# A change to a kernel

A Trainium2 kernel in raw Bass. Each change is traced through the code before it is run; then its result is given, and at the end why.

## The inputs

From the reference program:

~~~python
kernel_name = 'mk_perceiver_d1_seqx_r8_d314b1'
~~~

The reference program's inputs, by name, type and shape:

~~~text
x: float32 [16, 32, 512]
ctx_4096: float32 [16, 512, 512]
L0_xattn_x1_scale: float32 [1]
L0_xattn_x1_zp: float32 [1]
L0_xattn_x2_scale: float32 [1]
L0_xattn_x2_zp: float32 [1]
L0_attn_wq: float32 [512, 512]
L0_attn_bq: float32 [512]
L0_attn_wk: float32 [512, 512]
L0_attn_bk: float32 [512]
L0_attn_wv: float32 [512, 512]
L0_attn_bv: float32 [512]
L0_attn_wl: float32 [512, 512]
L0_attn_bl: float32 [512]
L0_ffn_A_w: float32 [512, 512]
L0_ffn_B_w: float32 [512, 512]
L0_ffn_Wq_w: float32 [16, 512]
L0_ffn_keys: float32 [64, 16]
~~~

## The kernel

This version passes the check below. Parts that the changes do not touch are left out, as marked.

~~~python
from contextlib import ExitStack
import concourse.bass as bass
from concourse import mybir
ALU = mybir.AluOpType
ACT = mybir.ActivationFunctionType
AX_X = mybir.AxisListType.X
F32 = mybir.dt.float32
BF16 = mybir.dt.bfloat16
U8 = mybir.dt.uint8
P = 128
Q = 32
LN_EPS = 1e-5
CENTER = 128.0
NEG = -3.0e38
S = Q // 2
SCALING = 2.0
# ... lines 17 to 19 left out
def view(ap, offset, dims):
    return bass.AP(ap.tensor, ap.offset + offset, [ap.ap[0]] + dims)
def build(nc, x, ctx, quant_in, biases_in, wqT, wkT, wvT, aT, bT, wrT, keysT, out):
    NB, L, D = x.shape
    TILES = NB * L // P
    BPT = P // L
    KC = D // P
    E, RD = keysT.shape[1], keysT.shape[0]
    RANK = aT.shape[1] // E
    H = 32
    HD = D // H
    HALF = KC // 2 * D
    LW = L + 1
    RS = 2 * BPT * LW
    assert L == Q and H == Q and HD == 16 and ctx.shape == (NB, D, D)
    with ExitStack() as stack:
# ... lines 36 to 42 left out
        sem_x_rest_in = sem("x_rest_in")
        sem_scalars_in = sem("scalars_in")
        sem_biases_in = sem("biases_in")
        sem_bias_row = sem("bias_row")
        sem_bias_spread = sem("bias_spread")
        sem_ones_row = sem("ones_row")
# ... lines 49 to 66 left out
        sem_ln1_stats = sem("ln1_stats")
        sem_ln1_mean = sem("ln1_mean")
# ... lines 69 to 74 left out
        sem_q1T_ready = sem("q1T_ready")
# ... lines 76 to 84 left out
        sem_ln2_mean = sem("ln2_mean")
        sem_ln2_eps = sem("ln2_eps")
        sem_ln2_rstd = sem("ln2_rstd")
        sem_h2_ready = sem("h2_ready")
        sem_h2_transposed = sem("h2_transposed")
        sem_h2T_ready = sem("h2T_ready")
# ... lines 91 to 93 left out
        sem_q_biased = sem("q_biased")
        sem_ctx_bf_pool = sem("ctx_bf_pool")
        sem_k_biased = sem("k_biased")
        sem_v_biased = sem("v_biased")
        sem_qT_ready = sem("qT_ready")
        sem_kT_ready = sem("kT_ready")
# ... lines 100 to 117 left out
        sem_h3T_ready = sem("h3T_ready")
# ... lines 119 to 128 left out
        sem_gate_ready = sem("gate_ready")
        sem_gate_sum = sem("gate_sum")
        sem_gate_recip = sem("gate_recip")
        sem_z_done = sem("z_done")
        sem_z_gated = sem("z_gated")
        sem_zg_transposed = sem("zg_transposed")
        sem_zgT_ready = sem("zgT_ready")
        sem_out_done = sem("out_done")
        sem_y_ready = sem("y_ready")
# ... lines 138 to 141 left out
        wq, wk, wv, wa, wb = (sb(n, [P, KC, D]) for n in ("wq", "wk", "wv", "wa", "wb"))
        wr = sb("wr", [P, KC, RD])
        keys = sb("keys", [RD, E])
        biases = sb("biases", [P, 3, D])
        bias_row = sb("bias_row", [1, 3 * D])
        ones_row = sb("ones_row", [1, P])
        ident = sb("ident", [P, P])
# ... lines 149 to 156 left out
        x_sb = sb("x_sb", [P, TILES, D])
# ... lines 158 to 163 left out
        cbf = sb("cbf", [P, BF_SLOTS, KC, D], BF16)
# ... lines 165 to 172 left out
        h2 = sb("h2", [P, D])
        h2T = sb("h2T", [P, KC, P])
        q_sb, k_sb = (sb(n, [P, D + HD]) for n in ("q_sb", "k_sb"))
        v_sb = sb("v_sb", [P, D])
        qT, kT, eT = (sb(n, [P, Q, H]) for n in ("qT", "kT", "eT"))
# ... lines 178 to 182 left out
        attn = sb("attn", [P, D])
        h3 = sb("h3", [P, D])
        h3T = sb("h3T", [P, KC, P])
        router_qT = sb("router_qT", [RD, P])
        r_scores = sb("r_scores", [P, 2, E])
        r_rest = sb("r_rest", [P, E])
        r_top = sb("r_top", [P, 2, 8])
        r_negmax = sb("r_negmax", [P, 1])
        r_exp = sb("r_exp", [P, 2, E])
        gate = sb("gate", [P, E])
        gate_sum = sb("gate_sum", [P, 1])
        gate_recip = sb("gate_recip", [P, 1])
        zg = sb("zg", [P, D])
        zgT = sb("zgT", [P, KC, P])
        q1 = sb("q1", [P, 2, D], BF16)
        h1 = sb("h1", [P, 2, D])
        ps1 = ps("ps1", [P, 2, 512])
        ps_att = ps("ps_att", [P, Q, H])
        ps_a = ps("ps_a", [P, D])
        ps_b = ps("ps_b", [P, D])
# ... lines 203 to 208 stand in the diff
        chunked = lambda w: w.rearrange("(c p) n -> p c n", p=P)
        vector_centres = (2, 3)
        def centred(n):
            by_vector = sum(m <= n for m in vector_centres)
            return (sem_ctx_bf, by_vector) if n in vector_centres else (sem_ctx_bf_pool, n + 1 - by_vector)
        def product_bank(step, tile):
            return (ps_a, ps_b)[(5 * tile + step) % 2]
        block = stack.enter_context(nc.Block())
        @block.sync
        def _(sp):
# ... lines 219 to 226 left out
            def load_x(first, end, landed):
                sp.dma_start(x_sb[:, first:end, :], x_dram[:, first:end, :]).then_inc(landed, 16)
# ... lines 229 to 238 left out
            load_x(2, TILES, sem_x_rest_in)
# ... lines 240 to 243 left out
            sp.dma_start(wa[:, :, :], chunked(aT)).then_inc(sem_a_in, 16)
            sp.dma_start(wb[:, :, :], chunked(bT)).then_inc(sem_b_in, 16)
# ... lines 246 to 256 left out
        def _(pool):
# ... lines 258 to 267 left out
            def rsqrt(norm, t, mean_sem, eps_sem, rstd_sem):
                pool.wait_ge(mean_sem, t + 1)
                nc.gpsimd.tensor_scalar(var_eps[:, norm, t:t + 1], mean_var[:, norm, t, 1:2], LN_EPS, None,
                                        ALU.add).then_inc(eps_sem, 1)
                pool.wait_ge(eps_sem, t + 1)
                nc.gpsimd.tensor_tensor(rstd[:, norm, t:t + 1], var_eps[:, norm, t:t + 1], minus_half[:, :],
                                        ALU.pow).then_inc(rstd_sem, 1)
            def center_ctx(n):
                if n >= NB:
                    return
                pool.wait_ge(sem_ctx_u8, n + 1)
                if n >= BF_SLOTS:
                    pool.wait_ge(sem_stage1_done, n - BF_SLOTS + 1)
                nc.gpsimd.tensor_scalar(cbf[:, n % BF_SLOTS, :, :], cu8[:, n % U8_SLOTS, :], -CENTER, 1.0,
                                        ALU.add, ALU.mult).then_inc(sem_ctx_bf_pool, 1)
            def finish_norm_3(t):
                rsqrt(2, t, sem_ln3_mean, sem_ln3_eps, sem_ln3_rstd)
                pool.wait_ge(sem_ln3_rstd, t + 1)
                nc.gpsimd.tensor_scalar(ln3_shift[:, t:t + 1], mean_var[:, 2, t, 0:1], rstd[:, 2, t:t + 1], -1.0,
                                        ALU.mult, ALU.mult).then_inc(sem_ln3_shift, 1)
            def residual_2(t):
                pool.wait_ge(sem_o_recip, t + 1)
                nc.gpsimd.tensor_tensor(attn[:, :].rearrange("p (h d) -> p h d", d=HD),
                                        oT[:, 0:HD, :].rearrange("p d h -> p h d"),
                                        view(o_recip[:, :], 0, [[1, H], [0, HD]]), ALU.mult).then_inc(sem_o_scaled, 1)
                pool.wait_ge(sem_o_scaled, t + 1)
                nc.gpsimd.tensor_tensor(x_sb[:, t, :], attn[:, :], x_sb[:, t, :], ALU.add).then_inc(sem_x2_ready, 1)
            def finish_norm_2(t):
                rsqrt(1, t, sem_ln2_mean, sem_ln2_eps, sem_ln2_rstd)
                pool.wait_ge(sem_ln2_rstd, t + 1)
                nc.gpsimd.tensor_scalar(ln2_shift[:, t:t + 1], mean_var[:, 1, t, 0:1], rstd[:, 1, t:t + 1], -1.0,
                                        ALU.mult, ALU.mult).then_inc(sem_ln2_shift, 1)
            def finish_norm_1(t):
                rsqrt(0, t, sem_ln1_mean, sem_ln1_eps, sem_ln1_rstd)
            finish_norm_1(0)
            for padded in (q_sb, k_sb):
                nc.gpsimd.memset(padded[:, D:], 0.0).then_inc(sem_q_pad, 1)
            nc.gpsimd.memset(vT[:, :, HD:HD + 1], 1.0).then_inc(sem_v_ones, 1)
            center_ctx(0)
# ... lines 307 to 319 stand in the diff
                if u + 2 < TILES:
                    center_ctx(BPT * (u + 2))
                if u + 1 < TILES:
                    finish_norm_2(u + 1)
                if u + 2 < TILES:
                    center_ctx(BPT * (u + 2) + 1)
                    center_ctx(BPT * (u + 2) + 2)
                    center_ctx(BPT * (u + 2) + 3)
            rsqrt(2, TILES - 1, sem_ln3_mean, sem_ln3_eps, sem_ln3_rstd)
        @block.scalar
        def _(act):
            def quantise_x(t):
                act.wait_ge(sem_ln1_done, t + 1)
                if t == 0:
                    act.wait_ge(sem_recip, 1)
                if t >= 2:
                    act.wait_ge(sem_q1_ready, t - 1)
                nc.scalar.activation(h1_u8[:, t % 2, :], h1[:, t % 2, :], ACT.Identity, bias=sc_in[:, 1:2],
                                     scale=sc_recip[:, 0:1]).then_inc(sem_x_u8, 1)
            def quantise_ctx(n):
# ... lines 340 to 354 left out
            def copy_h2T(t):
                act.wait_ge(sem_h2_transposed, t + 1)
                if t >= 1:
                    act.wait_ge(sem_v_done, t)
                nc.scalar.copy(h2T[:, :, :], ps_t1[:, :]).then_inc(sem_h2T_ready, 1)
            def exp_scores(t, part):
                half = slice(S * part, S * (part + 1))
                act.wait_ge(sem_s_shifted, 2 * t + part + 1)
                nc.scalar.activation(probs[:, half, :], probs[:, half, :], ACT.Exp,
                                     scale=HD ** -0.5).then_inc(sem_s_exp, 1)
            def apply_norm_3(t):
# ... lines 366 to 368 left out
                nc.scalar.activation(h3[:, :], x_sb[:, t, :], ACT.Identity, bias=ln3_shift[:, t:t + 1],
                                     scale=rstd[:, 2, t:t + 1]).then_inc(sem_h3_ready, 1)
            def copy_half(dst, half):
                return nc.scalar.copy(dst[:, KC // 2 * half:KC // 2 * (half + 1), :], ps_t[half][:, 0:D // 2])
            def copy_h3T(t):
                if t >= 1:
                    act.wait_ge(sem_z_done, t)
                for half in range(2):
                    act.wait_ge(sem_h3_transposed, 2 * t + half + 1)
                    copy_half(h3T, half).then_inc(sem_h3T_ready, 1)
            def copy_router_q(t):
# ... lines 380 to 382 left out
                nc.scalar.copy(router_qT[:, :], ps1[0:RD, 0, RS:RS + P]).then_inc(sem_router_q_ready, 1)
            def exp_gates(t):
                act.wait_ge(sem_r_masked, t + 1)
                act.wait_ge(sem_r_negmax, t + 1)
                if t >= 1:
                    act.wait_ge(sem_gate_ready, t)
                nc.scalar.activation(r_exp[:, :, :], r_scores[:, :, :], ACT.Exp,
                                     bias=r_negmax[:, 0:1]).then_inc(sem_r_exp, 1)
            def copy_zgT(t):
                if t >= 1:
                    act.wait_ge(sem_out_done, t)
                for half in range(2):
                    act.wait_ge(sem_zg_transposed, 2 * t + half + 1)
# ... lines 396 to 405 stand in the diff
                nc.scalar.activation(x_sb[:, t, :], x_sb[:, t, :], ACT.Identity, bias=row_term[:, t:t + 1],
                                     scale=1.0).then_inc(sem_x_shifted, 1)
            def apply_norm_2(t):
                act.wait_ge(sem_ln2_shift, t - 1)
                act.wait_ge(sem_h2_transposed, t)
                nc.scalar.activation(h2[:, :], x_sb[:, t, :], ACT.Identity, bias=ln2_shift[:, t:t + 1],
                                     scale=rstd[:, 1, t:t + 1]).then_inc(sem_h2_ready, 1)
            act.dma_start(sc_in[:, :], quant_in.partition_broadcast(P)).then_inc(sem_scalars_in, 16)
            act.dma_start(bias_row[:, :], biases_in.rearrange("(o b) d -> o (b d)", o=1)).then_inc(sem_biases_in, 16)
            quantise_x(0)
# ... lines 416 to 446 stand in the diff
                if u + 2 < TILES:
                    quantise_ctx(BPT * (u + 2))
                copy_router_q(u - 1)
                if u < TILES:
                    exp_scores(u, 0)
                if u + 1 < TILES:
                    apply_norm_2(u + 1)
                if u + 2 < TILES:
                    quantise_ctx(BPT * (u + 2) + 1)
                exp_gates(u - 1)
                if u < TILES:
                    exp_scores(u, 1)
# ... lines 459 to 464 stand in the diff
                    quantise_ctx(BPT * (u + 2) + 3)
        @block.vector
        def _(dve):
            def norm_stats(src, norm, t, stats_sem, mean_sem):
                nc.vector.bn_stats(stats[:, norm, t, :], src).then_inc(stats_sem, 1)
                dve.wait_ge(stats_sem, t + 1)
                nc.vector.bn_aggr(mean_var[:, norm, t, :], stats[:, norm, t, :]).then_inc(mean_sem, 1)
            def norm_apply(dst, src, norm, t, rstd_sem, done_sem):
                dve.wait_ge(rstd_sem, t + 1)
                nc.vector.tensor_scalar(dst, src, mean_var[:, norm, t, 0:1], rstd[:, norm, t:t + 1],
                                        ALU.subtract, ALU.mult).then_inc(done_sem, 1)
            def scalars():
                dve.wait_ge(sem_scalars_in, 16)
                nc.vector.reciprocal(sc_recip[:, :], sc_in[:, :]).then_inc(sem_recip, 1)
                nc.vector.tensor_scalar(sc_off[:, :], sc_in[:, 1:4:2], -1.0, CENTER,
                                        ALU.mult, ALU.add).then_inc(sem_consts, 1)
                nc.vector.tensor_tensor(sc_prod[:, :], sc_in[:, 0:1], sc_in[:, 2:3], ALU.mult).then_inc(sem_consts, 1)
                dve.wait_ge(sem_consts, 2)
                nc.vector.tensor_tensor(sc_row[:, :], sc_off[:, 1:2], sc_prod[:, :], ALU.mult).then_inc(sem_consts, 1)
                nc.vector.tensor_scalar(sc_base[:, :], sc_off[:, 0:1], float(D), None,
                                        ALU.mult).then_inc(sem_consts, 1)
            def center_q1(t):
                dve.wait_ge(sem_x_u8, t + 1)
                if t >= 2:
                    dve.wait_ge(sem_q1_transposed, t - 1)
                nc.vector.tensor_scalar(q1[:, t % 2, :], h1_u8[:, t % 2, :], CENTER, None, ALU.subtract, ALU.add,
                                        accum_out=q1_rowsum[:, t:t + 1]).then_inc(sem_q1_ready, 1)
# ... lines 492 to 498 stand in the diff
                    return
                if n == BPT - 1:
                    dve.wait_ge(sem_half_u8, 1)
                    nc.vector.tensor_scalar(cbf[:, n, 0:KC // 2, :], cu8[:, n, 0:HALF], CENTER, None,
# ... lines 503 to 513 left out
            def finish_product(t):
                dve.wait_ge(sem_stage1_done, BPT * (t + 1))
                ones_col = view(ps1[:, 0, :], L, [[512, 2], [LW, 2 * BPT]])
                nc.vector.tensor_scalar(colsum[:, :].rearrange("p (k g) -> p k g", k=2), ones_col, sc_off[:, 0:1],
                                        None, ALU.mult).then_inc(sem_colsum_scaled, 1)
# ... lines 519 to 521 left out
                for k in range(2):
                    G = 2 * BPT
                    nc.vector.tensor_tensor(
                        y1T[:, 2 * k:2 * k + 2, :].rearrange("p c n -> p (c n)").rearrange("p (g l) -> p g l", l=L),
                        view(ps1[:, k, :], 0, [[LW, G], [1, L]]),
                        view(colsum[:, :], G * k, [[1, G], [0, L]]), ALU.add).then_inc(sem_y1_ready, 1)
            def residual_1(t):
                dve.wait_ge(sem_y1_transposed, t + 1)
                dve.wait_ge(sem_x_shifted, t + 1)
                nc.vector.scalar_tensor_tensor(out=x_sb[:, t, :], in0=ps_t0[:, :], scalar=sc_prod[:, 0:1],
                                               in1=x_sb[:, t, :], op0=ALU.mult, op1=ALU.add).then_inc(sem_x1_ready, 1)
                dve.wait_ge(sem_x1_ready, t + 1)
                norm_stats(x_sb[:, t, :], 1, t, sem_ln2_stats, sem_ln2_mean)
            def norm_2(t):
                if t >= 1:
                    dve.wait_ge(sem_h2_transposed, t)
                norm_apply(h2[:, :], x_sb[:, t, :], 1, t, sem_ln2_rstd, sem_h2_ready)
# ... lines 539 to 546 left out
            def bias_k(t):
                dve.wait_ge(sem_k_done, t + 1)
                if t >= 1:
                    dve.wait_ge(sem_kT_ready, t)
                nc.vector.tensor_tensor(k_sb[:, 0:D], product_bank(1, t)[:, :], biases[:, 1, :],
                                        ALU.add).then_inc(sem_k_biased, 1)
            def bias_v(t):
                dve.wait_ge(sem_v_done, t + 1)
                if t >= 1:
                    dve.wait_ge(sem_vT_ready, t)
                nc.vector.tensor_tensor(v_sb[:, :], product_bank(2, t)[:, :], biases[:, 2, :],
                                        ALU.add).then_inc(sem_v_biased, 1)
            def spread_heads(dst, src, biased, done, t):
                if t == 0:
                    dve.wait_ge(sem_q_pad, 2)
                if t >= 1:
                    dve.wait_ge(sem_scores_done, 2 * t)
                dve.wait_ge(biased, t + 1)
                nc.vector.transpose(dst[:, :, :].rearrange("p i h -> p h i"),
                                    view(src[:, :], 0, [[HD, H], [1, Q]])).then_inc(done, 1)
            def transpose_v(t):
                if t == 0:
                    dve.wait_ge(sem_v_ones, 1)
                if t >= 1:
                    dve.wait_ge(sem_context_done, t)
                dve.wait_ge(sem_v_biased, t + 1)
                nc.vector.transpose(vT[:, :, 0:HD].rearrange("p i d -> p d i"),
                                    v_sb[:, :].rearrange("p (h d) -> p d h", d=HD)).then_inc(sem_vT_ready, 1)
            def softmax_shift(t, part):
                half = slice(S * part, S * (part + 1))
# ... lines 577 to 582 left out
            def transpose_probs(t, part):
                half = slice(S * part, S * (part + 1))
                dve.wait_ge(sem_s_exp, 2 * t + part + 1)
                if t >= 1:
                    dve.wait_ge(sem_context_done, t)
                nc.vector.transpose(eT[:, half, :], probs[:, half, :]).then_inc(sem_eT_ready, 1)
# ... lines 589 to 595 left out
            def residual_2(t):
# ... lines 597 to 601 left out
                nc.vector.tensor_tensor(x_sb[:, t, :], attn[:, :], x_sb[:, t, :], ALU.add).then_inc(sem_x2_ready, 1)
                dve.wait_ge(sem_x2_ready, t + 1)
            def norm_3(t):
                dve.wait_ge(sem_x2_ready, t + 1)
                norm_stats(x_sb[:, t, :], 2, t, sem_ln3_stats, sem_ln3_mean)
            def choose_experts(t):
# ... lines 608 to 610 left out
                nc.vector.tensor_copy(r_scores[:, 0, :], ps1[:, 1, RS:RS + E]).then_inc(sem_r_copied, 1)
# ... lines 612 to 615 left out
                nc.vector.tensor_scalar(r_negmax[:, :], r_top[:, 0, 0:1], -1.0, None,
                                        ALU.mult).then_inc(sem_r_negmax, 1)
# ... lines 618 to 621 left out
            def gates(t):
                dve.wait_ge(sem_r_exp, t + 1)
                nc.vector.tensor_tensor(gate[:, :], r_exp[:, 0, :], r_exp[:, 1, :], ALU.subtract)\
                    .then_inc(sem_gate_ready, 1)
            def sum_gates(t):
                dve.wait_ge(sem_gate_ready, t + 1)
                nc.vector.tensor_reduce(gate_sum[:, :], gate[:, :], AX_X, ALU.add).then_inc(sem_gate_sum, 1)
                dve.wait_ge(sem_gate_sum, t + 1)
                nc.vector.reciprocal(gate_recip[:, :], gate_sum[:, :]).then_inc(sem_gate_recip, 1)
            def gate_z(t):
                dve.wait_ge(sem_gate_ready, t + 1)
                dve.wait_ge(sem_z_done, t + 1)
                if t >= 1:
                    dve.wait_ge(sem_zg_transposed, 2 * t)
                z = product_bank(3, t + 1)
                for half in range(2):
                    experts = slice(E // 2 * half, E // 2 * (half + 1))
                    nc.vector.scalar_tensor_tensor(
                        out=zg[:, :].rearrange("p (e r) -> p e r", e=E)[:, experts],
# ... lines 641 to 646 stand in the diff
                nc.vector.scalar_tensor_tensor(out=x_sb[:, t, :], in0=product_bank(4, t + 1)[:, :],
                                               scalar=gate_recip[:, 0:1], in1=x_sb[:, t, :], op0=ALU.mult,
                                               op1=ALU.add).then_inc(sem_y_ready, 1)
            def last_residual_3():
                t = TILES - 1
                dve.wait_ge(sem_gate_recip, t + 1)
                for half in range(2):
# ... lines 654 to 660 stand in the diff
                if t >= 2:
                    dve.wait_ge(sem_x_u8, t - 1)
                norm_apply(h1[:, t % 2, :], x_sb[:, t, :], 0, t, sem_ln1_rstd, sem_ln1_done)
            def row_sum_term(t):
                dve.wait_ge(sem_q1_ready, t + 1)
                if t == 0:
                    dve.wait_ge(sem_consts, 4)
                nc.vector.tensor_scalar(row_term[:, t:t + 1], q1_rowsum[:, t:t + 1], sc_base[:, 0:1], sc_row[:, 0:1],
                                        ALU.add, ALU.mult).then_inc(sem_row_term, 1)
            scalars()
            dve.wait_ge(sem_x_in, 16)
            norm_stats(x_sb[:, 0, :], 0, 0, sem_ln1_stats, sem_ln1_mean)
            norm_1(0)
            center_q1(0)
            row_sum_term(0)
            copy_q1T(0)
            center_ctx(2)
            center_ctx(3)
# ... lines 679 to 734 stand in the diff
                choose_experts(u - 1)
                if u < TILES - 1:
                    softmax_shift(u, 1)
                    transpose_v(u)
# ... lines 739 to 747 stand in the diff
        def _(pe):
            def transpose_q1(t):
# ... lines 750 to 760 stand in the diff
            def spread_biases():
# ... lines 762 to 770 stand in the diff
                    pe.wait_ge(sem_q1T_ready, t + 1)
                    if t >= 1:
                        pe.wait_ge(sem_y1_ready, 2 * t)
                for b in range(first, end):
                    n = BPT * t + b
                    pe.wait_ge(*centred(n))
                    for m in range(KC):
                        col = (m % 2) * BPT * LW + b * LW
                        for c in range(KC):
                            last = nc.tensor.matmul(ps1[:, m // 2, col:col + LW],
                                                    cbf[:, n % BF_SLOTS, c, m * P:(m + 1) * P],
                                                    q1T[:, t, c, b, :], start=(c == 0), stop=(c == KC - 1))
                    last.then_inc(sem_stage1_done, 1)
            def transpose_y1(t):
                pe.wait_ge(sem_y1_ready, 2 * (t + 1))
                if t == 0:
                    pe.wait_ge(sem_identity, 1)
                    pe.wait_ge(sem_q1T_ready, 1)
                if t == 1:
                    pe.wait_ge(sem_x1_ready, 1)
                if t >= 2:
                    pe.wait_ge(sem_h3T_ready, 2 * (t - 2) + 1)
                for c in range(KC):
                    last = nc.tensor.transpose(ps_t0[:, c * P:(c + 1) * P], y1T[:, c, :], ident[:, :])
# ... lines 795 to 803 stand in the diff
                last.then_inc(sem_h2_transposed, 1)
            def transpose_halves(src, ready, done, t):
                for half in range(2):
                    if ready is sem_z_gated:
                        pe.wait_ge(ready, 2 * t + half + 1)
                    elif half == 0:
                        pe.wait_ge(ready, t + 1)
                    for c in range(KC // 2):
                        channels = slice((KC // 2 * half + c) * P, (KC // 2 * half + c + 1) * P)
                        last = nc.tensor.transpose(ps_t[half][:, c * P:(c + 1) * P], src[:, channels], ident[:, :])
# ... lines 814 to 822 stand in the diff
            def transpose_zg(t):
                pe.wait_ge(sem_x1_ready, min(t + 3, TILES))
                pe.wait_ge(sem_h3T_ready, 2 * (t + 1))
                transpose_halves(zg, sem_z_gated, sem_zg_transposed, t)
            def project(dst, aT, w, done, chunks=range(KC)):
                for c in chunks:
                    last = nc.tensor.matmul(dst[:, :], aT[:, c, :], w[:, c, :], start=(c == 0), stop=(c == KC - 1))
                if c == KC - 1:
                    last.then_inc(done, 1)
            def project_q(t, chunks=range(KC)):
                if chunks[0] == 0:
                    pe.wait_ge(sem_h2T_ready, t + 1)
                    if t == 0:
                        pe.wait_ge(sem_wq_in, 16)
                        pe.wait_ge(sem_bias_spread, 3)
                    if t == 1:
                        pe.wait_ge(sem_k_biased, 1)
                    if t >= 2:
                        pe.wait_ge(sem_z_gated, 2 * (t - 1))
                project(product_bank(0, t), h2T, wq, sem_q_done, chunks)
            def project_k(t):
                if t == 0:
                    pe.wait_ge(sem_wk_in, 16)
                if t == 1:
                    pe.wait_ge(sem_v_biased, 1)
                if t >= 2:
                    pe.wait_ge(sem_y_ready, t - 1)
                project(product_bank(1, t), h2T, wk, sem_k_done)
            def project_v(t, chunks):
                if chunks[0] == 0:
                    if t == 0:
                        pe.wait_ge(sem_wv_in, 16)
                    pe.wait_ge(sem_q_biased, t + 1)
                project(product_bank(2, t), h2T, wv, sem_v_done, chunks)
            def router_q(t):
                if t == 0:
                    pe.wait_ge(sem_router_in, 32)
                for c in range(KC):
                    if c % (KC // 2) == 0:
                        pe.wait_ge(sem_h3T_ready, 2 * t + 2 * c // KC + 1)
                    last = nc.tensor.matmul(ps1[0:RD, 0, RS:RS + P], wr[:, c, :], h3T[:, c, :], start=(c == 0),
                                            stop=(c == KC - 1))
                last.then_inc(sem_router_q_done, 1)
            def router_scores(t):
                pe.wait_ge(sem_router_q_ready, t + 1)
                nc.tensor.matmul(ps1[:, 1, RS:RS + E], router_qT[:, :], keys[:, :], start=True,
                                 stop=True).then_inc(sem_router_done, 1)
            def scores(t, part):
                if part == 0:
                    pe.wait_ge(sem_qT_ready, t + 1)
                    pe.wait_ge(sem_kT_ready, t + 1)
                    if t >= 1:
                        pe.wait_ge(sem_oT_ready, t)
                for i in range(S * part, S * (part + 1)):
                    for j in range(BPT):
                        rows = slice(Q * j, Q * j + HD)
                        last = nc.tensor.matmul(ps_att[Q * j:Q * j + H, i, :], qT[rows, i, :], kT[rows, i, :],
                                                start=True, stop=True)
                last.then_inc(sem_scores_done, 1)
            def context(t, part):
# ... lines 883 to 885 left out
                for i in range(S * part, S * (part + 1)):
                    for j in range(BPT):
                        rows = slice(Q * j, Q * (j + 1))
                        last = nc.tensor.matmul(ps_att[rows, i, 0:HD + 1], eT[rows, i, :], vT[rows, i, :],
                                                start=True, stop=True)
                if part == 1:
                    last.then_inc(sem_context_done, 1)
            def bottleneck(t, chunks):
# ... lines 894 to 903 stand in the diff
                if t == 0:
                    pe.wait_ge(sem_b_in, 16)
                pe.wait_ge(sem_v_biased, t + 2)
# ... lines 907 to 962 stand in the diff
                    bottleneck(u - 1, range(KC))
# ... lines 964 to 969 stand in the diff
                    bottleneck(u - 1, first)
                    context(u, 0)
                    bottleneck(u - 1, second)
# ... lines 973 to 987 stand in the diff
_TRANSPOSED = ["L0_attn_wq", "L0_attn_wk", "L0_attn_wv", "L0_ffn_A_w", "L0_ffn_B_w", "L0_ffn_Wq_w", "L0_ffn_keys"]
def kernel(**inputs):
    import numpy as _np
# ... lines 991 to 997 left out
    laid.append(("biases", _np.stack([_np.asarray(inputs[n]) for n in _BIASES])))
# ... lines 999 to 1007 left out
~~~

## The check

Each version is built for the chip and then run in the instruction-level simulator with its race detector on. The run must end, and the outputs must be finite and agree with the reference within bounds. A version can fail by a data race, a semaphore race, a deadlock, NaN or inf, wrong values, a read of memory that it has not written, or a refusal by the build. The simulator fills memory that was never written with NaN and refuses most reads of bytes that still belong to an earlier tile.

## Change 1, to the kernel above

~~~diff
--- before.py
+++ after.py
@@ -203,6 +203,9 @@
         ps_t0 = ps("ps_t0", [P, 512])
         ps_t1 = ps("ps_t1", [P, 512])
         ps_t = [ps_t0, ps_t1]
+        bias_banks = [ps_a[:, :], ps_b[:, :], ps_att[:, 0:S, :].rearrange("p i h -> p (i h)")]
+        last_z = [ps_att[:, S * half:S * half + S // 2, :].rearrange("p i h -> p (i h)") for half in range(2)]
+        q1_banks = [ps_t0, ps_t1, ps_t0, ps_t0]
         x_dram = x.rearrange("b l d -> (b l) d").rearrange("(t p) d -> p t d", p=P)
         out_dram = out.rearrange("b l d -> (b l) d").rearrange("(t p) d -> p t d", p=P)
         ctx_dram = ctx.rearrange("n (p c) d -> n p (c d)", c=KC)
@@ -307,13 +310,16 @@
             center_ctx(1)
             finish_norm_1(1)
             rsqrt(1, 0, sem_ln2_mean, sem_ln2_eps, sem_ln2_rstd)
+            pool.wait_ge(sem_h2_ready, 1)
             for n in range(BPT, 2 * BPT):
                 center_ctx(n)
+            rsqrt(1, 1, sem_ln2_mean, sem_ln2_eps, sem_ln2_rstd)
+            pool.wait_ge(sem_h2_ready, 2)
+            center_ctx(2 * BPT)
             finish_norm_1(2)
+            for n in range(2 * BPT + 1, 3 * BPT):
+                center_ctx(n)
             finish_norm_1(3)
-            rsqrt(1, 1, sem_ln2_mean, sem_ln2_eps, sem_ln2_rstd)
-            for n in range(2 * BPT, 3 * BPT):
-                center_ctx(n)
             for u in range(1, TILES):
                 residual_2(u - 1)
                 finish_norm_3(u - 1)
@@ -396,10 +402,10 @@
                     copy_half(zgT, half).then_inc(sem_zgT_ready, 1)
             def copy_bias(i):
                 act.wait_ge(sem_bias_row, i + 1)
-                nc.scalar.copy(biases[:, i, :], (ps_a, ps_b)[i % 2][:, :]).then_inc(sem_bias_spread, 1)
+                nc.scalar.copy(biases[:, i, :], bias_banks[i]).then_inc(sem_bias_spread, 1)
             def copy_q1T(t):
                 act.wait_ge(sem_q1_transposed, t + 1)
-                src = ps_t[t % 2][:, 0:D // 2].bitcast(BF16).rearrange("p (c b l) -> p c b l", c=KC, l=L)
+                src = q1_banks[t][:, 0:D // 2].bitcast(BF16).rearrange("p (c b l) -> p c b l", c=KC, l=L)
                 nc.scalar.copy(q1T[:, t, :, :, 0:L], src).then_inc(sem_q1T_ready, 1)
             def shift_x(t):
                 act.wait_ge(sem_row_term, t + 1)
@@ -416,31 +422,27 @@
             for n in range(BPT):
                 quantise_ctx(n)
             shift_x(0)
+            quantise_x(1)
             for i in range(3):
                 copy_bias(i)
             quantise_ctx(BPT)
-            quantise_x(1)
             copy_h2T(0)
-            quantise_ctx(BPT + 1)
             copy_q1T(1)
             shift_x(1)
-            quantise_ctx(BPT + 2)
-            quantise_ctx(BPT + 3)
+            for n in range(BPT + 1, 2 * BPT):
+                quantise_ctx(n)
+            exp_scores(0, 0)
+            quantise_ctx(2 * BPT)
+            copy_h2T(1)
+            exp_scores(0, 1)
+            quantise_ctx(2 * BPT + 1)
             quantise_x(2)
-            quantise_x(3)
-            quantise_ctx(2 * BPT)
-            exp_scores(0, 0)
-            exp_scores(0, 1)
+            quantise_ctx(2 * BPT + 2)
             copy_q1T(2)
             shift_x(2)
-            copy_h2T(1)
-            quantise_ctx(2 * BPT + 1)
-            quantise_ctx(2 * BPT + 2)
             quantise_ctx(2 * BPT + 3)
+            quantise_x(3)
             for u in range(1, TILES + 1):
-                if u == 1:
-                    copy_q1T(3)
-                    shift_x(3)
                 if u < TILES:
                     apply_norm_3(u - 1)
                 copy_h3T(u - 1)
@@ -459,6 +461,9 @@
                 if u + 2 < TILES:
                     quantise_ctx(BPT * (u + 2) + 2)
                 copy_zgT(u - 1)
+                if u == 1:
+                    copy_q1T(3)
+                    shift_x(3)
                 if u + 1 < TILES:
                     copy_h2T(u + 1)
                 if u + 2 < TILES:
@@ -492,7 +497,7 @@
             def copy_q1T(t):
                 dve.wait_ge(sem_q1_transposed, t + 1)
                 dve.wait_ge(sem_ones_q1, 1)
-                src = ps_t[t % 2][:, 0:D // 2].bitcast(BF16).rearrange("p (c b l) -> p c b l", c=KC, l=L)
+                src = q1_banks[t][:, 0:D // 2].bitcast(BF16).rearrange("p (c b l) -> p c b l", c=KC, l=L)
                 nc.vector.tensor_copy(q1T[:, t, :, :, 0:L], src).then_inc(sem_q1T_ready, 1)
             def center_ctx(n):
                 if n >= NB:
@@ -641,6 +646,18 @@
                         in0=z[:, :].rearrange("p (e r) -> p e r", e=E)[:, experts], scalar=SCALING,
                         in1=view(gate[:, :], E // 2 * half, [[1, E // 2], [0, RANK]]), op0=ALU.mult,
                         op1=ALU.mult).then_inc(sem_z_gated, 1)
+            def last_gate_z():
+                t = TILES - 1
+                dve.wait_ge(sem_gate_ready, t + 1)
+                dve.wait_ge(sem_zg_transposed, 2 * t)
+                for half in range(2):
+                    experts = slice(E // 2 * half, E // 2 * (half + 1))
+                    dve.wait_ge(sem_z_done, t + 1 + half)
+                    nc.vector.scalar_tensor_tensor(
+                        out=zg[:, :].rearrange("p (e r) -> p e r", e=E)[:, experts],
+                        in0=last_z[half].rearrange("p (e r) -> p e r", r=RANK), scalar=SCALING,
+                        in1=view(gate[:, :], E // 2 * half, [[1, E // 2], [0, RANK]]), op0=ALU.mult,
+                        op1=ALU.mult).then_inc(sem_z_gated, 1)
             def residual_3(t):
                 dve.wait_ge(sem_out_done, t + 1)
                 dve.wait_ge(sem_gate_recip, t + 1)
@@ -654,7 +671,7 @@
                     columns = slice(D // 2 * half, D // 2 * (half + 1))
                     dve.wait_ge(sem_out_done, t + 1 + half)
                     nc.vector.scalar_tensor_tensor(out=x_sb[:, t, columns],
-                                                   in0=product_bank(4 - half, t + 1)[:, 0:D // 2],
+                                                   in0=(ps_a, ps_b)[half][:, 0:D // 2],
                                                    scalar=gate_recip[:, 0:1], in1=x_sb[:, t, columns],
                                                    op0=ALU.mult, op1=ALU.add).then_inc(sem_y_ready, 1)
             def norm_1(t):
@@ -679,56 +696,55 @@
             dve.wait_ge(sem_x1_in, 16)
             norm_stats(x_sb[:, 1, :], 0, 1, sem_ln1_stats, sem_ln1_mean)
             finish_product(0)
+            norm_1(1)
             residual_1(0)
-            norm_1(1)
+            center_q1(1)
             norm_2(0)
-            center_q1(1)
             row_sum_term(1)
             bias_q(0)
             spread_heads(qT, q_sb, sem_q_biased, sem_qT_ready, 0)
             bias_k(0)
             spread_heads(kT, k_sb, sem_k_biased, sem_kT_ready, 0)
-            dve.wait_ge(sem_x_rest_in, 16)
-            for t in range(2, TILES):
-                norm_stats(x_sb[:, t, :], 0, t, sem_ln1_stats, sem_ln1_mean)
             finish_product(1)
-            bias_v(0)
-            norm_1(2)
-            norm_1(3)
             residual_1(1)
             softmax_shift(0, 0)
+            norm_2(1)
+            bias_v(0)
+            transpose_v(0)
+            transpose_probs(0, 0)
             softmax_shift(0, 1)
+            dve.wait_ge(sem_x_rest_in, 16)
+            norm_stats(x_sb[:, 2, :], 0, 2, sem_ln1_stats, sem_ln1_mean)
+            transpose_probs(0, 1)
+            norm_1(2)
+            norm_stats(x_sb[:, 3, :], 0, 3, sem_ln1_stats, sem_ln1_mean)
             center_q1(2)
             row_sum_term(2)
-            transpose_v(0)
-            norm_2(1)
-            transpose_probs(0, 0)
-            transpose_probs(0, 1)
-            center_q1(3)
-            row_sum_term(3)
             for u in range(1, TILES + 1):
                 if 2 <= u < TILES:
                     residual_3(u - 2)
                 transpose_context(u - 1)
                 if u < TILES:
                     bias_q(u)
+                    spread_heads(qT, q_sb, sem_q_biased, sem_qT_ready, u)
                     norm_3(u - 1)
+                    bias_k(u)
+                    spread_heads(kT, k_sb, sem_k_biased, sem_kT_ready, u)
                     if u + 1 < TILES:
                         finish_product(u + 1)
-                    spread_heads(qT, q_sb, sem_q_biased, sem_qT_ready, u)
-                    bias_k(u)
-                    spread_heads(kT, k_sb, sem_k_biased, sem_kT_ready, u)
                     softmax_shift(u, 0)
                     if u + 1 < TILES:
                         residual_1(u + 1)
+                    if u == 1:
+                        norm_1(3)
                     bias_v(u)
                     transpose_probs(u, 0)
                 else:
                     residual_2(u - 1)
                     norm_stats(x_sb[:, u - 1, :], 2, u - 1, sem_ln3_stats, sem_ln3_mean)
-                    residual_3(u - 2)
                     dve.wait_ge(sem_h3_transposed, 2 * (u - 1))
                     norm_apply(h3[:, :], x_sb[:, u - 1, :], 2, u - 1, sem_ln3_rstd, sem_h3_ready)
+                    residual_3(u - 2)
                 if u == TILES - 1:
                     transpose_v(u)
                     softmax_shift(u, 1)
@@ -739,9 +755,15 @@
                 if u == TILES - 1:
                     transpose_probs(u, 1)
                 gates(u - 1)
-                gate_z(u - 1)
+                if u < TILES:
+                    gate_z(u - 1)
+                else:
+                    last_gate_z()
                 if u < TILES - 1:
                     transpose_probs(u, 1)
+                if u == 1:
+                    center_q1(3)
+                    row_sum_term(3)
                 sum_gates(u - 1)
             last_residual_3()
         @block.tensor
@@ -750,11 +772,11 @@
                 pe.wait_ge(sem_q1_ready, t + 1)
                 if t == 0:
                     pe.wait_ge(sem_identity_bf, 1)
-                elif t == 2:
+                if t == 2:
                     pe.wait_ge(sem_x1_ready, 2)
-                else:
-                    pe.wait_ge(sem_h2T_ready, (t + 1) // 2)
-                dst = ps_t[t % 2][:, 0:D // 2].bitcast(BF16)
+                if t == 3:
+                    pe.wait_ge(sem_zgT_ready, 1)
+                dst = q1_banks[t][:, 0:D // 2].bitcast(BF16)
                 for c in range(KC):
                     last = nc.tensor.transpose(dst[:, c * P:(c + 1) * P], q1[:, t % 2, c::KC], ident_bf[:, :])
                 last.then_inc(sem_q1_transposed, 1)
@@ -762,9 +784,7 @@
                 pe.wait_ge(sem_biases_in, 16)
                 pe.wait_ge(sem_ones_row, 1)
                 for i in range(3):
-                    if i == 2:
-                        pe.wait_ge(sem_bias_spread, 1)
-                    nc.tensor.matmul((ps_a, ps_b)[i % 2][:, :], ones_row[:, :], bias_row[:, D * i:D * (i + 1)],
+                    nc.tensor.matmul(bias_banks[i], ones_row[:, :], bias_row[:, D * i:D * (i + 1)],
                                      start=True, stop=True).then_inc(sem_bias_row, 1)
             def product(t, first=0, end=BPT):
                 if first == 0:
@@ -795,9 +815,10 @@
                 last.then_inc(sem_y1_transposed, 1)
             def transpose_h2(t):
                 pe.wait_ge(sem_h2_ready, t + 1)
-                if t == 1:
-                    pe.wait_ge(sem_q1T_ready, 2)
-                if t >= 2:
+                if t <= 1:
+                    pe.wait_ge(sem_h2T_ready, t)
+                    pe.wait_ge(sem_q1T_ready, t + 1)
+                else:
                     pe.wait_ge(sem_zgT_ready, 2 * (t - 1))
                 for c in range(KC):
                     last = nc.tensor.transpose(ps_t1[:, c * P:(c + 1) * P], h2[:, c * P:(c + 1) * P], ident[:, :])
@@ -814,9 +835,10 @@
                     last.then_inc(done, 1)
             def transpose_h3(t):
                 if t == 0:
-                    pe.wait_ge(sem_q1T_ready, TILES)
+                    pe.wait_ge(sem_q1T_ready, 3)
                 else:
                     pe.wait_ge(sem_zgT_ready, 2 * t)
+                    pe.wait_ge(sem_q1T_ready, TILES)
                 if t + 1 < TILES:
                     pe.wait_ge(sem_h2T_ready, t + 2)
                 transpose_halves(h3, sem_h3_ready, sem_h3_transposed, t)
@@ -894,10 +916,7 @@
                 if chunks[0] == 0:
                     if t == 0:
                         pe.wait_ge(sem_a_in, 16)
-                    if t + 1 < TILES:
-                        pe.wait_ge(sem_k_biased, t + 2)
-                    else:
-                        pe.wait_ge(sem_y_ready, t)
+                    pe.wait_ge(sem_k_biased, t + 2)
                 project(product_bank(3, t + 1), h3T, wa, sem_z_done, chunks)
             def output(t):
                 pe.wait_ge(sem_zgT_ready, 2 * t + 1)
@@ -907,56 +926,70 @@
                 project(product_bank(4, t + 1), zgT, wb, sem_out_done, range(0, KC // 2))
                 pe.wait_ge(sem_zgT_ready, 2 * t + 2)
                 project(product_bank(4, t + 1), zgT, wb, sem_out_done, range(KC // 2, KC))
-            def last_output():
-                for half in range(2):
-                    for c in range(KC):
-                        if half == 0 and c % (KC // 2) == 0:
-                            pe.wait_ge(sem_zgT_ready, 2 * (TILES - 1) + 2 * c // KC + 1)
-                        last = nc.tensor.matmul(product_bank(4 - half, TILES)[:, 0:D // 2], zgT[:, c, :],
-                                                wb[:, c, D // 2 * half:D // 2 * (half + 1)], start=(c == 0),
-                                                stop=(c == KC - 1))
+            def last_z_half(half, chunks):
+                for c in chunks:
+                    last = nc.tensor.matmul(last_z[half], h3T[:, c, :], wa[:, c, D // 2 * half:D // 2 * (half + 1)],
+                                            start=(c == 0), stop=(c == KC - 1))
+                if c == KC - 1:
+                    last.then_inc(sem_z_done, 1)
+            def last_transpose_zg(half):
+                pe.wait_ge(sem_z_gated, 2 * (TILES - 1) + half + 1)
+                pe.wait_ge(sem_h3T_ready, 2 * TILES)
+                for c in range(KC // 2 * half, KC // 2 * (half + 1)):
+                    last = nc.tensor.transpose(ps_t[half][:, c % (KC // 2) * P:(c % (KC // 2) + 1) * P],
+                                               zg[:, c * P:(c + 1) * P], ident[:, :])
+                last.then_inc(sem_zg_transposed, 1)
+            def last_output(half, chunks):
+                if half == 0:
+                    pe.wait_ge(sem_zgT_ready, 2 * (TILES - 1) + chunks[-1] // (KC // 2) + 1)
+                for c in chunks:
+                    last = nc.tensor.matmul((ps_a, ps_b)[half][:, 0:D // 2], zgT[:, c, :],
+                                            wb[:, c, D // 2 * half:D // 2 * (half + 1)], start=(c == 0),
+                                            stop=(c == KC - 1))
+                if c == KC - 1:
                     last.then_inc(sem_out_done, 1)
             def keep_clock_up(count):
                 for _ in range(count):
                     nc.tensor.matmul(ps1[:, 0, 512 - P:512], ident[:, :], ident[:, :], start=True, stop=True)
             first, second = range(0, KC // 2), range(KC // 2, KC)
+            most, rest = range(0, KC - 1), range(KC - 1, KC)
             transpose_q1(0)
             spread_biases()
             product(0)
             transpose_y1(0)
+            transpose_q1(1)
             keep_clock_up(8)
             transpose_h2(0)
             project_q(0)
-            transpose_q1(1)
             project_k(0)
             product(1, 0, BPT - 1)
             project_v(0, first)
             product(1, BPT - 1, BPT)
+            scores(0, 0)
+            transpose_y1(1)
             project_v(0, second)
-            transpose_y1(1)
-            scores(0, 0)
             scores(0, 1)
-            transpose_q1(2)
             transpose_h2(1)
             project_q(1, first)
             context(0, 0)
             project_q(1, second)
+            transpose_q1(2)
             context(0, 1)
             for u in range(1, TILES):
                 if u >= 2:
                     project_q(u)
-                if u + 1 < TILES:
+                    if u + 1 < TILES:
+                        product(u + 1)
+                project_k(u)
+                if u == 1:
                     product(u + 1)
-                if u == 1:
-                    transpose_q1(3)
-                project_k(u)
-                project_v(u, first)
+                project_v(u, most)
                 transpose_h3(u - 1)
                 scores(u, 0)
                 if u + 1 < TILES:
                     transpose_y1(u + 1)
                 router_q(u - 1)
-                project_v(u, second)
+                project_v(u, rest)
                 router_scores(u - 1)
                 scores(u, 1)
                 if u + 1 < TILES:
@@ -964,6 +997,8 @@
                     context(u, 0)
                     transpose_zg(u - 1)
                     output(u - 1)
+                    if u == 1:
+                        transpose_q1(3)
                     transpose_h2(u + 1)
                     context(u, 1)
                 else:
@@ -973,15 +1008,21 @@
                     context(u, 1)
                     transpose_zg(u - 1)
                     output(u - 1)
-                    keep_clock_up(16)
+                    keep_clock_up(5)
             t = TILES - 1
             transpose_h3(t)
             router_q(t)
-            bottleneck(t, range(0, 1))
+            last_z_half(0, range(0, 1))
             router_scores(t)
-            bottleneck(t, range(1, KC))
-            transpose_zg(t)
-            last_output()
+            last_z_half(0, range(1, KC))
+            last_z_half(1, first)
+            last_transpose_zg(0)
+            last_z_half(1, second)
+            last_output(0, first)
+            last_transpose_zg(1)
+            last_output(1, first)
+            last_output(0, second)
+            last_output(1, second)
 _PLAIN = ["x", "ctx_4096"]
 _QUANT = ["L0_xattn_x1_scale", "L0_xattn_x1_zp", "L0_xattn_x2_scale", "L0_xattn_x2_zp"]
 _BIASES = ["L0_attn_bq", "L0_attn_bk", "L0_attn_bv"]
~~~

### Trace

1. The diff, hunk by hunk. Sizes: L=32, D=512, KC=4, BPT=4. `q1_banks` has four entries and `copy_q1T(3)` runs, so TILES=4.
 - Names: `bias_banks` (ps_a, ps_b, first bank of ps_att), `last_z` (256 columns in each ps_att bank), `q1_banks` (t0, t1, t0, t0).
 - Pool prologue: waits on `sem_h2_ready`, with `rsqrt`, `center_ctx` and `finish_norm_1` reordered.
 - Scalar: bias and q1T sources; prologue reordered. `quantise_x(3)` stays before the loop, and `copy_q1T(3)`/`shift_x(3)` move after `copy_zgT(0)`.
 - Vector: q1T source, `last_gate_z`, last residual banks, prologue reordered. `norm_1(3)` moves into u=1 after `residual_1(2)`; `center_q1(3)` moves to the end of u=1; `residual_3(2)` comes later in u=4.
 - Tensor: waits in `transpose_q1`, `transpose_h2`, `transpose_h3` and `bottleneck`; bias loop without its wait; last tile split in halves; issue order changed.

2. Bias banks. `nc.tensor.matmul(bias_banks[i], ...)` writes 512 fp32 columns. `ps_att[:, 0:S, :]` is 16*32 = 512 columns, one 2 KiB bank, the limit of one matmul. The three outputs are separate banks, so the dropped wait for `i == 2` is not needed. Can `scores(0, 0)` overwrite bank 0 of ps_att before `copy_bias(2)` reads it? `project_q(0)` waits `sem_bias_spread, 3` and precedes the scores. Closed.

3. `last_z`. Half 0 covers `ps_att[:, 0:8, :]`, half 1 `ps_att[:, 16:24, :]`: one bank each. Are context(3)'s results read before PE writes there? `router_q(3)` waits for h3T(3), which descends from h3(3), from x2 of tile 3, and from `transpose_context(3)`. Closed on the visible lines. Within the last tile, `last_z_half(1, first)` writes the second bank while Vector may read half 0 from the first. Different banks do not collide.

4. Last output. `last_output(0)` writes ps_a, last read by `gate_z(2)` (bank (18)%2 = 0). `last_output(1)` writes ps_b, last read by `residual_3(2)` (bank (19)%2 = 1). The direct wait on `sem_y_ready` is gone. `last_transpose_zg(1)` waits `sem_z_gated` 8, incremented by Vector after `residual_3(2)` in its strict FIFO. The Trainium skill states that FIFO for ScalarE and VectorE. This rests on one engine finishing in order; it is a thin chain, left as a small doubt.

5. ps_t1 in the prologue. PE issues `transpose_y1(0)`, `transpose_q1(1)`, `keep_clock_up(8)`, `transpose_h2(0)`. `transpose_q1(1)` writes `ps_t1[:, 0:256]` as 512 bf16. `transpose_h2(0)` writes all 512 fp32 columns of ps_t1. Does it wait for the q1 copy? With t=0 it waits `sem_h2T_ready, 0` and `sem_q1T_ready, 1`; the second is met by Vector's `copy_q1T(0)`. Scalar runs `copy_h2T(0)` and only then `copy_q1T(1)`. `copy_h2T(0)` waits `sem_h2_transposed` 1, so `copy_q1T(1)` always comes after the overwrite. It reads fp32 words of h2 as pairs of bf16. Both accesses are ordered, so this is no race; the bytes are wrong. The low halves of fp32 words are nearly arbitrary, and about one in 256 has an all-ones bf16 exponent, so NaN or inf patterns are likely in q1T tile 1. This is a real fault on every schedule.

6. Pool prologue. `pool.wait_ge(sem_h2_ready, 1)` is met by `norm_2(0)`, whose `sem_ln2_rstd` 1 was issued just above. Contexts 4 to 7 follow, then product(1), `finish_product(1)`, and `residual_1(1)` after `transpose_y1(1)`. `rsqrt(1, 1)` then meets `norm_2(1)`, giving h2_ready 2. `softmax_shift(0, 0)` stands before `norm_2(1)` and needs `scores(0, 0)`, issued before `transpose_y1(1)`. No cycle here. The reuse waits of cu8 are in left-out lines and are not guessed at.

7. Tile 2's norm. `norm_stats(2)` follows `softmax_shift(0, 1)`. Pool's `finish_norm_1(2)` follows `center_ctx(8)`, fed by `quantise_ctx(8)`, which Scalar issues before `copy_h2T(1)`. `norm_1(2)` gives `sem_ln1_done` 3, `quantise_x(2)` runs, `center_q1(2)` gives q1_ready 3, and PE's `transpose_q1(2)` waits `sem_x1_ready` 2, incremented by `residual_1(1)`. `copy_q1T(2)` and `shift_x(2)` pass. Pool then reaches `finish_norm_1(3)` after `quantise_ctx(11)`.

8. Tile 3's norm. Scalar issues `quantise_x(3)` immediately before `for u in range(1, TILES + 1)`. It executes `act.wait_ge(sem_ln1_done, t + 1)`, i.e. 4. Who gives the fourth increment? Only `norm_apply` inside `norm_1` names that semaphore, and `norm_1(3)` is now under `if u == 1:` on Vector, behind `residual_1(2)`.
 `residual_1(2)` executes `dve.wait_ge(sem_y1_transposed, 3)`. The third increment is PE's `transpose_y1(2)`, issued in u=1 after `transpose_h3(0)` and `scores(1, 0)`.
 `transpose_h3(0)` calls `transpose_halves(h3, sem_h3_ready, ...)`, whose half 0 executes `pe.wait_ge(ready, t + 1)`, so `sem_h3_ready` 1.
 The first increment of `sem_h3_ready` is Scalar's `apply_norm_3(0)`, the first call in the u=1 loop body. Vector raises it only in its u=TILES branch, and Pool's `finish_norm_3` does not raise it.
 Scalar cannot reach `apply_norm_3(0)` while held in `quantise_x(3)`.

9. Can anything break that circle? Scalar (`quantise_x(3)`) waits on Vector (`norm_1(3)`), behind `residual_1(2)`, which waits on PE (`transpose_y1(2)`), behind `transpose_h3(0)`, which waits on Scalar (`apply_norm_3(0)`). All three queues are in program order for these instructions: PE's reorder concerns only LDWEIGHTS. In the old code `norm_1(3)` ran on Vector in the prologue, so `quantise_x(3)` could pass before the loop. The circle depends on neither timing nor slot counts; no schedule escapes it.

10. Remaining places. `transpose_q1(3)` writes ps_t0 after `sem_zgT_ready` 1, the copy that read ps_t0 for zg(0). `transpose_h3(1)` waits `sem_q1T_ready` 4, reached by `copy_q1T(3)` after `copy_zgT(0)`. `transpose_h3(0)` waits 3, which covers `q1_banks[2]` in ps_t0. `bottleneck` is called only for t up to 2, so `sem_k_biased, t + 2` is at most 4 and reachable. `last_gate_z` waits z_done 4, then 5, matching the two halves' increments. These close.

11. Weighing. Two faults hold on every schedule. The overwrite of q1T(1) in ps_t1 comes earlier in the run, but it spoils data without stopping any queue. It would be reported first only if non-finite intermediate values are checked as they are written. The circle of step 8 stops Scalar, Vector and PE before any comparison of outputs. The forecast is a hang, with NaN from step 5 as the main alternative.

Verdict before the run: it deadlocks (chance of passing: 2 in 100).

### Result

The version produced NaN or inf.

~~~text
NonfiniteError: ps_t1 has 144 nan elements, 0.2197265625%
~~~

## Trying a fix

Step 5: the 144 elements, 0.22 percent of 65536, fit the 128 x 512 bf16 view `copy_q1T(1)` reads after `transpose_h2(0)` overwrote ps_t1. Tile 1 needs ps_t0, free after `residual_1(0)`. Step 8's circle is separate; `quantise_x(3)` must follow `apply_norm_3(0)`.

~~~diff
--- before.py
+++ after.py
@@ -206,5 +206,5 @@
         bias_banks = [ps_a[:, :], ps_b[:, :], ps_att[:, 0:S, :].rearrange("p i h -> p (i h)")]
         last_z = [ps_att[:, S * half:S * half + S // 2, :].rearrange("p i h -> p (i h)") for half in range(2)]
-        q1_banks = [ps_t0, ps_t1, ps_t0, ps_t0]
+        q1_banks = [ps_t0, ps_t0, ps_t0, ps_t0]
         x_dram = x.rearrange("b l d -> (b l) d").rearrange("(t p) d -> p t d", p=P)
         out_dram = out.rearrange("b l d -> (b l) d").rearrange("(t p) d -> p t d", p=P)
@@ -442,5 +442,4 @@
             shift_x(2)
             quantise_ctx(2 * BPT + 3)
-            quantise_x(3)
             for u in range(1, TILES + 1):
                 if u < TILES:
@@ -463,4 +462,5 @@
                 copy_zgT(u - 1)
                 if u == 1:
+                    quantise_x(3)
                     copy_q1T(3)
                     shift_x(3)
@@ -773,6 +773,6 @@
                 if t == 0:
                     pe.wait_ge(sem_identity_bf, 1)
-                if t == 2:
-                    pe.wait_ge(sem_x1_ready, 2)
+                if t in (1, 2):
+                    pe.wait_ge(sem_x1_ready, t)
                 if t == 3:
                     pe.wait_ge(sem_zgT_ready, 1)
~~~

Tile 1's q1 now enters ps_t0 after `residual_1(0)` has read it, and `transpose_y1(1)` follows its copy through product(1). `quantise_x(3)` now follows `norm_1(3)` and still precedes `center_q1(3)` and `copy_q1T(3)`. No counts change. The remaining risk is a race or stall in left-out waits, or in the last tile's split, which neither fault allowed to be tested; the visible chains close. Chance of passing: 85 in 100.

The patched version passed the check.

The pass confirms the two moves together; neither was run alone, so no run showed the circle, and the patched version was not run on a chip. The patch cures the fault. It gives up tile 1's separate bank. The wait at t=1 adds nothing: `center_q1(1)` stands behind `residual_1(0)`. "Needs ps_t0" and "must follow" are too strong: `copy_q1T(1)` before `copy_h2T(0)` with `sem_q1T_ready, 2`, and `norm_1(3)` before `softmax_shift(1, 0)`, would serve by the printed lines; neither was run.

## Why change 1 failed

The deciding rule comes from the code: a transpose that overwrites columns of a shared PSUM bank has to be ordered, directly or through other waits, after the copy of what those columns held, and that copy may not be queued behind the new transpose's own copy. Before the change `transpose_q1(1)` waited for `sem_h2T_ready` 1 and `transpose_h2(1)` for `sem_q1T_ready` 2, so each use of the bank ended before the next began.

The circle, which no run showed, has its rule too: a wait may not stand in a queue ahead of an instruction that its own increment depends on. `norm_1(3)` in Vector's prologue kept it before.

A chip would be harmed too (not run): the semaphores force the same overwrite there.

The trace in hindsight. Step 5 reached the cause; step 11 ranked it wrongly. It says the overwrite "would be reported first only if non-finite intermediate values are checked as they are written" and puts the hang ahead. The check as printed lists NaN or inf among its failures, and the message names a PSUM tensor, not an output. The NaN patterns are met when `copy_q1T(1)` reads the bank, in Scalar's prologue, before `quantise_x(3)`. Step 5 gave one in 256 but never multiplied it out: 32768 low halves give about 128 expected values, which makes a NaN practically certain, while the hang comes later in the same queue.

The circle of steps 8 and 9 stands in the printed lines, but the failing run stopped before it could show. Step 8 leaves out a second link: `transpose_y1(2)` also waits for `sem_h3T_ready` 1, from `copy_h3T(0)`, so a place directly after `apply_norm_3(0)` would still hang. The patched version has `quantise_x(3)` after `copy_zgT(0)` in u=1, past both.

To carry over. When a reordering lets two results share the same columns of a PSUM bank, check that the second is ordered after the first one's own copy, whatever the dtypes. Where the late copy would read the bytes as another dtype, multiply out how many values would be NaN. With two certain faults, rank them by which instruction comes first in the queue that meets both.
